# A change to a kernel

A Trainium2 kernel in raw Bass. Each change is traced through the code before it is run; then its result is given, and at the end why.

## The inputs

From the reference program:

~~~python
kernel_name = 'mk_sandwich_d1_jaxref_r8_1482c4'
_drawn_inputs = setup_inputs
def setup_inputs(seed: int=0):
    np.random.seed(seed)
    _w = jnp.asarray
    def _L0_attn_setup():
        import jax, jax.numpy as jnp
        import numpy as np
        B, N, E = (2, 256, 256)
        H, D = (16, 128)
        BASE = 10000.0
        def rope(t, offset=0):
            d = t.shape[-1]
            pos = jnp.arange(t.shape[1], dtype=jnp.float32) + offset
            inv = BASE ** (-jnp.arange(0, d, 2, dtype=jnp.float32) / d)
            ang = pos[:, None] * inv[None, :]
            cos = jnp.cos(ang)[None, :, None, :]
            sin = jnp.sin(ang)[None, :, None, :]
            t1, t2 = (t[..., :d // 2], t[..., d // 2:])
            return jnp.concatenate([t1 * cos - t2 * sin, t2 * cos + t1 * sin], axis=-1)
        key = jax.random.key(seed)
        ks = jax.random.split(key, 6)
        s = lambda k, shape, fan: jax.random.normal(k, shape, jnp.float32) / np.sqrt(fan)
        return {'x': jax.random.normal(ks[0], (B, N, E), jnp.float32), 'Wq': s(ks[1], (H * D, E), E), 'Wkv': s(ks[2], (2 * D, E), E), 'Wkvh': s(ks[3], (2 * H, E), E), 'Wg': s(ks[4], (2 * H, E), E), 'Wout': s(ks[5], (E, H * D), H * D)}
    _L0_attn_in = _L0_attn_setup()
    def _L0_ffn_setup():
        import jax, jax.numpy as jnp
        import numpy as np
        GROUP_SIZE = 64
        def ternary_quant(w_fp32, g=GROUP_SIZE):
            w = w_fp32.astype(jnp.bfloat16)
            w_g = w.reshape(-1, g)
            scale = jnp.clip(jnp.mean(jnp.abs(w_g), axis=-1, keepdims=True), 1e-08, None)
            q = jnp.clip(jnp.round(w_g / scale), -1, 1)
            w_hat = (q * scale).reshape(w.shape)
            return w + jax.lax.stop_gradient(w_hat - w)
        def rms_norm(x):
            eps = jnp.finfo(x.dtype).eps.astype(jnp.float32)
            xf = x.astype(jnp.float32)
            inv = jax.lax.rsqrt(jnp.mean(xf * xf, axis=-1, keepdims=True) + eps)
            return (xf * inv).astype(x.dtype)
        key = jax.random.key(seed)
        k1, k2, k3 = jax.random.split(key, 3)
        B, S, D = (2, 256, 256)
        H = 4 * D
        x = jax.random.normal(k1, (B, S, D), dtype=jnp.float32).astype(jnp.bfloat16)
        w_gate_up = jax.random.normal(k2, (2 * H, D), dtype=jnp.float32) * 0.02
        w_proj = jax.random.normal(k3, (D, H), dtype=jnp.float32) * 0.02
        return {'x': x, 'w_gate_up': w_gate_up, 'w_proj': w_proj}
    _L0_ffn_in = _L0_ffn_setup()
    _d = {'L0_attn_x': _L0_attn_in['x'], 'L0_attn_Wq': _L0_attn_in['Wq'], 'L0_attn_Wkv': _L0_attn_in['Wkv'], 'L0_attn_Wkvh': _L0_attn_in['Wkvh'], 'L0_attn_Wg': _L0_attn_in['Wg'], 'L0_attn_Wout': _L0_attn_in['Wout'], 'L0_ffn_w_gate_up': _L0_ffn_in['w_gate_up'], 'L0_ffn_w_proj': _L0_ffn_in['w_proj']}
    _x0 = _d['L0_attn_x']
    _d['L0_attn_x'] = jax.random.normal(jax.random.fold_in(jax.random.key(seed), 1), (16, 256, 256), dtype=_x0.dtype)
    del _x0
    return _d
def setup_inputs(seed=0):
    import zlib
    import numpy as np
    out = dict(_drawn_inputs(seed))
    spreads = {}
    factors = {}
    for name, (base, spread) in spreads.items():
        noise = np.random.default_rng([zlib.crc32(name.encode()), seed]).standard_normal(out[name].shape)
        drawn = base * np.exp(spread * noise) if base else spread * noise
        out[name] = jnp.asarray(drawn.astype(out[name].dtype))
    for name, factor in factors.items():
        out[name] = (out[name] * factor).astype(out[name].dtype)
    return out
~~~

## The kernel

This version passes the check below. Parts that the changes do not touch are left out, as marked.

~~~python
from contextlib import ExitStack
import numpy as np
import concourse.bass as bass
from concourse import mybir
F32 = mybir.dt.float32
F32R = mybir.dt.float32r
BF16 = mybir.dt.bfloat16
ACT = mybir.ActivationFunctionType
ALU = mybir.AluOpType
AX = mybir.AxisListType
P = 128
BATCH, N, E = 16, 256, 256
H, D = 16, 128
FF = 4 * E
# ... lines 15 to 22 left out
PAIRS = H // HP
# ... lines 24 to 27 left out
LAG = dict(project=0, cos=0, swap=0, key=0, rope=1, score=1, softmax=2, turn=3, value=4, out=5)
DRAIN = LAG["out"] + 3
VH_STEP = 1
FRONT = dict(turn=0, split=0, split_lo=1, keys=1, gates=2, gates_one=2, key_swap=2, key_cos=3, key_sin=3, key_rope=4,
             decay_a=3, decay_b=4, coef=5, weigh=5, sum=5, store=6, made=5, taken=5, turned=6, values_hi=7, values_lo=7, vh=7)
AHEAD = dict(stats_a=3, stats_b=4, invert=5, norm_a=6, norm_b=7)
FIRST = dict(stats_a=0, stats_b=0, invert=0, norm_a=1, norm_b=1, turn=2, split=2, split_lo=3, keys=3, gates=4,
             gates_one=4, key_swap=4, key_cos=5, key_sin=5, key_rope=6, decay_a=5, decay_b=6, coef=6, weigh=6, sum=6,
# ... lines 36 to 47 left out
ROUND = 2 * PAIRS
ROWS_STEP = 1
KH_LEAD = 2
PLACE_DVE = {PAIRS - 6: 0, PAIRS - 4: 1, PAIRS - 2: 2, PAIRS: 3}
PLACE_POOL = {PAIRS: 4, PAIRS + 1: 5}
def sandwich_kernel(nc, x, wq, wkv, wkvh, wg, wout, wgu, wproj, rope, out):
    ctx = ExitStack()
    with ctx:
# ... lines 56 to 60 left out
        wq_hi = sb("wq_hi", [P, ET, H, D], F32R)
        wq_lo = sb("wq_lo", [P, ET, H, D], F32R)
# ... lines 63 to 66 left out
        wo_hi = sb("wo_hi", [P, H, E], F32R)
        wo_lo = sb("wo_lo", [P, H, E], F32R)
        tables = sb("tables", [P, 4, N])
        ident = sb("ident", [P, P])
# ... lines 71 to 80 left out
        vh_col = [sb(f"vh_col{i}", [P, NT, 2 * H]) for i in range(2)]
# ... lines 82 to 99 left out
        q_rot = [carve(HP, N) for _ in range(2)]
        q_cos = [carve(HP, N) for _ in range(2)]
        q_swap = [carve(HP, N) for _ in range(2)]
        kh_all = [carve(HP, N) for _ in range(4)]
# ... lines 104 to 107 left out
        T = [carve(HP, 3 * P) for _ in range(2)]
        k_head = [carve(HP, N) for _ in range(2)]
# ... lines 110 to 112 left out
        gate_e = carve(N)
# ... lines 114 to 116 left out
        kv_cum = [carve(N) for _ in range(2)]
# ... lines 118 to 120 left out
        w_words = [carve(FF // 2) for _ in range(4)]
        w_bf, w_signs, w_other, w_tern = (a.bitcast(BF16) for a in w_words)
        keys_at = used[0]
        keys = [carve(N) for _ in range(2)][::-1]
# ... lines 125 to 130 left out
        QF = 4
        stage_q0 = spare[:, 0:QF * E].rearrange("p (h e) -> p h e", e=E)
        used[0] = w_stage_at
        stage_q1 = carve(H - QF, E)
# ... lines 135 to 140 left out
        w_final = [carve(FF // 2) for _ in range(CHUNKS)]
# ... lines 142 to 145 left out
        hid = [carve(FT, N) for _ in range(2)]
        x2n = [carve(NT, E) for _ in range(2)]
        assert used[0] <= y_at
        used[0] = T_at
        sig = [carve(FC * N) for _ in range(2)]
        zn = [carve(NT, E) for _ in range(2)]
# ... lines 152 to 183 left out
        kh_dram = nc.dram_tensor("kh_rows", [BATCH, H, N], F32, kind="Internal").ap()
        psum = ctx.enter_context(nc.psum_tensor("psum", [P, 8, 512], F32))
        bank = [psum[:, i, :] for i in range(8)]
        Q_BANK, O_BANK, Y_BANK, F_BANK = bank[0], bank[5], bank[6], bank[7]
        S_BANK, PT_BANK = bank[1:3], bank[3:5]
# ... lines 189 to 195 left out
        w_turned, w_hi_done, w_lo_done = sem("w_turned"), sem("w_hi_done"), sem("w_lo_done")
# ... lines 197 to 199 left out
        kg_ready, k_swapped, k_cos_done, k_sin_done, k_ready = (
            sem(k) for k in ("kg_ready", "k_swapped", "k_cos_done", "k_sin_done", "k_ready"))
        gate_exp, gate_one, decay_done, coef_done, kvw_done, cum_done = (
            sem(k) for k in ("gate_exp", "gate_one", "decay_done", "coef_done", "kvw_done", "cum_done"))
# ... lines 204 to 211 left out
        q_ready, q_swapped, q_cosined, q_sined, q_roped = (
            sem(k) for k in ("q_ready", "q_swapped", "q_cosined", "q_sined", "q_roped"))
# ... lines 214 to 219 left out
        wt_rows, wt_in, wt_stored, wt_back = (sem(f"wt_{k}") for k in ("rows", "in", "stored", "back"))
# ... lines 221 to 265 left out
        def chunks_done(c0, of=1):
# ... lines 267 to 289 left out
            for s in range(FDRAIN):
                step(BATCH, s)
        def x2_rows(u, i):
            return x2n[i] if u else xn
        def place_at(g0, s, where):
            if isinstance(g0, int) and g0 + s >= STEPS - PAIRS:
                return where.get(g0 + s - (STEPS - PAIRS))
        def x_tiles(g0):
            return x_batch(g0, NT * E // PAIRS)
# ... lines 299 to 306 stand in the diff
        turns += [(("q", 2 * i), wq_hi, wq_lo) for i in range(H // 2)]
        turns += [(("o", 2 * i), wo_hi, wo_lo) for i in range(H // 2)]
        turns = [(*a, b, max([i + 1 for i in range(n) if turn_banks[i] == b], default=0))
                 for n, (a, b) in enumerate(zip(turns, turn_banks))]
        def turn_target(what, w):
            if what == "kv":
                return w[:, :, :], lambda b: b.rearrange("p (k c) -> p k c", k=ET)
            if what == "hg":
                return w[:, :, 0:4 * H], lambda b: b[:, 0:ET * 4 * H].rearrange("p (k c) -> p k c", k=ET)
# ... lines 316 to 319 left out
        def is_first(g0, s):
            return isinstance(g0, int) and g0 + s == 0
        def later_turns(g0, s):
            if isinstance(g0, int) and g0 == 0 and s + 1 < len(LATER_STEPS):
                return range(LATER_STEPS[s], LATER_STEPS[s + 1])
            return ()
        @block.sync
        def _(sp):
# ... lines 328 to 331 left out
            sp.dma_start(stage_hg[0:2 * H, :], wkvh).then_inc(w_in["hg"], 16)
            sp.dma_start(stage_hg[2 * H:4 * H, :], wg).then_inc(w_in["hg"], 16)
            q_rows = wq.rearrange("(t p) e -> p t e", p=P)
            sp.dma_start(stage_q0, q_rows[:, 0:QF, :]).then_inc(w_in["q0"], 16)
            sp.dma_start(tables[:, :, :], rope).then_inc(tables_in, 16)
            sp.dma_start(X[:, NT:2 * NT, :], tile_rows[:, NT:2 * NT, :]).then_inc(x_second, 16)
            sp.dma_start(stage_q1, q_rows[:, QF:H, :]).then_inc(w_in["q1"], 16)
# ... lines 339 to 345 left out
            def store_kh(c0, par):
                row = kh_flat[bass.ds(address(c0 * (H * N // PAIRS)), H * N)]
                sp.wait_ge(cum_done, c0 + PAIRS)
                sp.dma_start(row.rearrange("(h n) -> h n", n=N), kv_cum[par][0:H, :]).then_inc(kh_stored, 16)
            def spread_kh(g0, p):
                g = g0 + p
                if isinstance(g, int) and not g < STEPS:
                    return
                row = kh_flat[bass.ds(address(g * (H * N // PAIRS)), HP * N)]
                at_least(sp, k_scaled, g - 3)
                if p % PAIRS == 0:
                    sp.wait_ge(kh_stored, g * (16 // PAIRS) + 16)
                elif is_first(g, -1):
                    sp.wait_ge(kh_stored, 16)
                sp.dma_start(kh_all[p % 4], row.rearrange("(h n) -> h n", n=N).partition_broadcast(P))\
                  .then_inc(kh_in[p % 4], 16)
            def batch(g0, par, steps):
                for s in range(steps):
                    if isinstance(g0, int) and g0 == STEPS - PAIRS and s == 0:
                        sp.wait_ge(wt_in, 16 + 16 * CHUNKS)
                        sp.wait_ge(wt_stored, 16 + 16 * CHUNKS)
                        for c in range(CHUNKS):
                            sp.dma_start(w_final[c], tern_dram[c]).then_inc(wt_back, 16)
# ... lines 369 to 375 stand in the diff
                        if c < CHUNKS - ET:
                            o = o.rearrange("p (t e) -> p t e", e=E)
                        sp.dma_start(o, i_).then_inc(wt_rows, 16)
                    if isinstance(g0, int) and g0 == 0 and s == PAIRS - 1:
                        sp.wait_ge(w_turned, len(turns))
                        sp.dma_start(w_stage.rearrange("p (t e) -> p t e", e=E), gu_rows[0]).then_inc(wt_in, 16)
                        sp.dma_start(X[:, half:TILES, :], tile_rows[:, half:TILES, :]).then_inc(x_rest, 16)
                    c0 = chunk_at(g0, s, "next_load")
                    if c0 is not None:
                        rows = rows_flat[bass.ds(address(c0 * (P * FF // ROUND) + P * FF // 2), P * FF)]
                        sp.wait_ge(wt_rows, 16 * CHUNKS)
                        sp.dma_start(w_stage, rows.rearrange("(p f) -> p f", f=FF)).then_inc(wt_in, 16)
                    c0 = chunk_at(g0, s, "store_chunk")
                    if c0 is not None:
                        rows = tern_flat[bass.ds(address(c0 * (P * FF // 2 // ROUND) - P * FF // 4), P * FF // 2)]
# ... lines 391 to 397 stand in the diff
            out_rows = out.rearrange("b (t p) e -> p (b t) e", p=P)
            with sp.Fori(0, BATCH - 3, 2) as u:
                for i in range(2):
                    rows = out_rows[:, bass.ds(address((u + i) * NT), NT), :]
                    sp.wait_ge(res_done, u + i + 1)
                    sp.dma_start(rows, res[i]).then_inc(stored[i], 16)
            sp.wait_ge(res_done, BATCH - 1)
            sp.dma_start(out_rows[:, TILES - 2 * NT:TILES - NT, :], res[0]).then_inc(stored[0], 16)
# ... lines 406 to 411 left out
        def _(pool):
            nc.gpsimd.memset(minus_half[:, :], -0.5).then_inc(zeroed, 1)
            nc.gpsimd.memset(ident[:, :], 0.0).then_inc(zeroed, 1)
# ... lines 415 to 419 left out
            for m in (ident, ident_bf):
# ... lines 421 to 425 left out
            def invert_x(c0):
# ... lines 427 to 430 left out
                nc.gpsimd.tensor_tensor(ln1_minus, ln1_agg[:, :, 0], minus_one, ALU.mult).then_inc(ln1_neg, PAIRS)
# ... lines 432 to 435 left out
                nc.gpsimd.tensor_tensor(ln1_bias, ln1_minus, ln1_rstd, ALU.mult).then_inc(ln1_biased, PAIRS)
            def key_sin(c0):
                pool.wait_ge(k_swapped, c0 + PAIRS)
                nc.gpsimd.tensor_tensor(k_swap, k_swap, sink, ALU.mult).then_inc(k_sin_done, PAIRS)
            def key_rope(c0, par):
                pool.wait_ge(k_sin_done, c0 + PAIRS)
                pool.wait_ge(k_cos_done, c0 + PAIRS)
                at_least(pool, k_scaled, c0 - PAIRS)
                nc.gpsimd.tensor_tensor(keys[par], k_cos, k_swap, ALU.add).then_inc(k_ready, PAIRS)
            def invert_y(c0):
# ... lines 446 to 448 left out
                nc.gpsimd.tensor_tensor(ln2_minus, ln2_agg[:, :, 0], minus_one, ALU.mult).then_inc(ln2_neg, PAIRS)
# ... lines 450 to 453 left out
                nc.gpsimd.tensor_tensor(ln2_bias, ln2_minus, ln2_rstd, ALU.mult).then_inc(ln2_biased, PAIRS)
# ... lines 455 to 458 left out
            def queries_sin(g0, s):
                at = pair_at(g0, s, LAG["rope"])
                if at:
                    g, p, _ = at
                    swap, spread = q_swap[p % 2], sinq.unsqueeze(1).to_broadcast([P, HP, N])
                    pool.wait_ge(q_swapped, g + 1)
                    nc.gpsimd.tensor_tensor(swap, swap, spread, ALU.mult).then_inc(q_sined, 1)
            def queries_add(g0, s):
                at = pair_at(g0, s, LAG["rope"])
                if at:
                    g, p, _ = at
                    pool.wait_ge(q_sined, g + 1)
                    pool.wait_ge(q_cosined, g + 1)
                    at_least(pool, s_ready, (g - 2) * HP + HP)
                    nc.gpsimd.tensor_tensor(q_rot[p % 2], q_cos[p % 2], q_swap[p % 2], ALU.add).then_inc(q_roped, 1)
            def scale_keys(g0, par, s):
                at = pair_at(g0, s, LAG["key"])
                if at:
                    g, p, _ = at
# ... lines 478 to 481 left out
                    nc.gpsimd.tensor_tensor(k_head[p % 2], keys[par].unsqueeze(1).to_broadcast([P, HP, N]), kh_all[p % 4],
                                            ALU.mult).then_inc(k_scaled, 1)
            def normalise(g0, s):
                at = pair_at(g0, s, LAG["softmax"])
                if at:
                    g, p, _ = at
# ... lines 488 to 490 left out
                    nc.gpsimd.tensor_tensor(tb, tb, r.unsqueeze(3).to_broadcast([P, HP, 3, P]), ALU.mult).then_inc(p_ready, 1)
            def weights_scale(g0, s):
                c0 = chunk_at(g0, s, "scale")
                if c0 is not None:
                    pool.wait_ge(wt_summed, chunks_done(c0))
                    nc.gpsimd.tensor_scalar(w_scale, w_sums, 1.0 / GROUP, 1e-8, ALU.mult, ALU.max).then_inc(wt_scaled, ROUND)
                    nc.gpsimd.tensor_scalar(w_half, w_sums, 0.5 / GROUP, 0.5e-8, ALU.mult, ALU.max)\
                        .then_inc(wt_scaled, ROUND)
                    nc.gpsimd.tensor_scalar(w_below, w_sums, -0.5 / GROUP, -0.5e-8, ALU.mult, ALU.min)\
# ... lines 500 to 505 left out
            def invert_x2(u):
# ... lines 507 to 510 left out
                nc.gpsimd.tensor_tensor(x2_minus, x2_agg[:, :, 0], minus_one, ALU.mult).then_inc(x2_neg, 1)
# ... lines 512 to 515 left out
                nc.gpsimd.tensor_tensor(x2_bias, x2_minus, x2_rstd, ALU.mult).then_inc(x2_biased, 1)
            def invert_z(u, i):
# ... lines 518 to 521 left out
                nc.gpsimd.tensor_tensor(z_minus, z_agg[:, :, 0], minus_one, ALU.mult).then_inc(z_neg, 1)
# ... lines 523 to 526 left out
                nc.gpsimd.tensor_tensor(z_bias, z_minus, z_rstd, ALU.mult).then_inc(z_biased, 1)
# ... lines 528 to 539 left out
            def step(u0, s):
# ... lines 541 to 549 left out
                at = unit_at(u0, s, FLAG["out"])
                if at and not last_unit(at[0]):
                    add_x(*at)
                at = unit_at(u0, s, FLAG["z"])
                if at:
                    invert_z(*at)
                at = unit_at(u0, s, FLAG["up"])
                if at:
                    split_hidden(*at, 2)
# ... lines 559 to 565 stand in the diff
                    scale_keys(g0, par, s)
                    c0 = front_at(g0, s, "invert")
                    if c0 is not None:
                        invert_x(c0)
                    c0 = tail_at(g0, s, "invert")
                    if c0 is not None:
                        invert_y(c0)
                    c0 = front_at(g0, s, "key_sin")
                    if c0 is not None:
                        key_sin(c0)
                    c0 = front_at(g0, s, "key_rope")
                    if c0 is not None:
                        key_rope(c0, 1 - par)
                    c0 = tail_at(g0, s, "add")
                    if c0 is not None:
                        residual(c0)
                    weights_scale(g0, s)
                    place_down(g0, s)
                    if first_unit_at(g0, s, "invert"):
                        invert_x2(0)
                    early_unit_step(g0, s, step)
# ... lines 587 to 595 stand in the diff
        def _(pe):
            def three_passes(o, pairs_hi_lo, start=True, stop=True, skip=False):
                passes = [ab for ah, al, bh, bl in pairs_hi_lo for ab in ((ah, bh), (ah, bl), (al, bh))]
                for i, (a, b) in enumerate(passes):
# ... lines 600 to 605 stand in the diff
                at_least(pe, w_lo_done, left)
                came = ("q0" if what[1] < QF else "q1") if kind == "q" else kind
                pe.wait_ge(w_in[came], 32 if kind == "hg" else 16)
                b = bank[b]
                if kind == "kv":
                    blocks = [(b[:, (k * 2 + t) * P:(k * 2 + t + 1) * P], stage_kv[:, t, k * P:(k + 1) * P])
                              for k in range(ET) for t in range(2)]
                elif kind == "hg":
                    blocks = [(b[:, k * 4 * H:(k + 1) * 4 * H], stage_hg[0:4 * H, k * P:(k + 1) * P]) for k in range(ET)]
                elif kind == "q":
                    stage, first = (stage_q0, what[1]) if what[1] < QF else (stage_q1, what[1] - QF)
                    blocks = [(b[:, (k * 2 + j) * P:(k * 2 + j + 1) * P], stage[:, first + j, k * P:(k + 1) * P])
                              for k in range(ET) for j in range(2)]
                else:
                    blocks = [(b[:, (j * ET + t) * P:(j * ET + t + 1) * P],
                               stage_o[:, t, (what[1] + j) * D:(what[1] + j + 1) * D])
                              for j in range(2) for t in range(ET)]
                for o, i_ in blocks:
                    n = i_.shape[0]
                    last = nc.tensor.transpose(o, i_, ident[0:n, 0:n])
                last.then_inc(w_turned, 1)
            def turn_x(c0, par):
                at_least(pe, vh_copied, c0)
                if c0 == 0:
                    for t in range(NT):
                        pe.wait_ge(ln1_done, (t + 1) * (PAIRS // NT))
                        for k in range(ET):
                            last = nc.tensor.transpose(FIRST_BANK[:, k * N + t * P:k * N + (t + 1) * P],
                                                       xn[:, t, k * P:(k + 1) * P], ident[:, :])
# ... lines 635 to 639 left out
                for k in range(ET):
                    for t in range(NT):
                        last = nc.tensor.transpose(F_BANK[:, k * N + t * P:k * N + (t + 1) * P],
                                                   xn[:, t, k * P:(k + 1) * P], ident[:, :])
                last.then_inc(xt_turned, PAIRS)
            def project_keys(c0, par):
                pe.wait_ge(xt_lo_done, c0 + PAIRS)
                xs = [(xt_hi[par][:, k, :], xt_lo[par][:, k, :]) for k in range(ET)]
                three_passes(F_BANK[:, 0:N], [(wkv_hi[:, k, 0:D], wkv_lo[:, k, 0:D], *xs[k]) for k in range(ET)])
                three_passes(F_BANK[:, N:2 * N], [(whg_hi[:, k, :], whg_lo[:, k, :], *xs[k]) for k in range(ET)])\
                    .then_inc(kg_ready, PAIRS)
            def first_keys():
                halves = ((F_BANK[:, 0:N], wkv_hi, wkv_lo, slice(0, D)), (F_BANK[:, N:2 * N], whg_hi, whg_lo, slice(0, P)))
                pe.wait_ge(w_lo_done, 2)
# ... lines 654 to 660 left out
                for o, hi, _, c in halves:
# ... lines 662 to 665 left out
            def project_values(c0, par):
                if c0 > 0:
                    pe.wait_ge(cum_done, c0 + PAIRS)
                b = F_BANK if c0 else FIRST_BANK
# ... lines 670 to 674 left out
            def make_values(c0, par):
                pe.wait_ge(cum_done, c0 + PAIRS)
                three_passes(F_BANK[:, 0:N], [(wkv_hi[:, k, D:2 * D], wkv_lo[:, k, D:2 * D], xt_hi[par][:, k, :],
                                               xt_lo[par][:, k, :]) for k in range(ET)]).then_inc(v_made, PAIRS)
            def turn_values(c0, par):
                pe.wait_ge(v_taken, c0 - PAIRS)
                for t in range(NT):
                    last = nc.tensor.transpose(F_BANK[:, N + t * 2 * H:N + (t + 1) * 2 * H],
                                               kv_cum[par][0:2 * H, t * P:(t + 1) * P], ident[0:2 * H, 0:2 * H])
                last.then_inc(vh_turned, PAIRS)
                for t in range(NT):
                    last = nc.tensor.transpose(F_BANK[:, t * D:(t + 1) * D], v_flat[:, t * P:(t + 1) * P], ident[:, :])
                last.then_inc(v_ready, PAIRS)
            def turn_vh(c0, par):
                pe.wait_ge(cum_done, c0 + PAIRS)
                pe.wait_ge(v_lo_done, c0 + PAIRS)
                for t in range(NT):
                    last = nc.tensor.transpose(F_BANK[:, t * 2 * H:(t + 1) * 2 * H], kv_cum[par][0:2 * H, t * P:(t + 1) * P],
                                               ident[0:2 * H, 0:2 * H])
                last.then_inc(vh_turned, PAIRS)
            def spread_first():
                pe.wait_ge(cum_done, PAIRS)
                for j in range(HP):
                    last = nc.tensor.matmul(S_BANK[0][:, j * N:(j + 1) * N], ident[0:2 * H, j:j + 1].to_broadcast([2 * H, P]),
                                            kv_cum[0][0:2 * H, :], start=True, stop=True, skip_group_check=True)
                last.then_inc(kh_spread, 1)
            def project(g0, par, s):
                at = pair_at(g0, s, LAG["project"])
                if at:
                    g, p, _ = at
                    if p == 0:
                        pe.wait_ge(xt_lo_done, g0 + PAIRS)
                    if g0 == 0:
                        pe.wait_ge(w_lo_done, 3 + p)
                    at_least(pe, q_swapped, g)
                    for j in range(HP):
                        h = p * HP + j
                        last = three_passes(Q_BANK[:, j * N:(j + 1) * N],
                                            [(wq_hi[:, k, h, :], wq_lo[:, k, h, :], xt_hi[par][:, k, :],
                                              xt_lo[par][:, k, :]) for k in range(ET)])
                    last.then_inc(q_ready, 1)
            def score(g0, par, s):
                at = pair_at(g0, s, LAG["score"])
                if at:
                    g, p, _ = at
# ... lines 720 to 722 left out
                    if is_first(g0, g):
                        pe.wait_ge(v_lo_done, PAIRS)
                    for j in range(HP):
                        sj = S_BANK[j]
# ... lines 727 to 731 left out
            def turn(g0, par, s):
                at = pair_at(g0, s, LAG["turn"])
                if at:
                    g, p, _ = at
                    tb = T[p % 2]
                    if isinstance(g0, int) and g == 0:
                        pe.wait_ge(w_lo_done, max(last_turn[3], last_turn[4]))
                    pe.wait_ge(p_ready, g + 1)
                    for j in range(HP):
                        b = PT_BANK[j]
                        at_least(pe, pt_lo_done, head_count(g - 1, j))
                        nc.tensor.transpose(b[:, 0:P], tb[:, j, 2 * P:3 * P], ident[:, :])
                        nc.tensor.transpose(b[:, P:2 * P], tb[:, j, 0:P], ident[:, :])
                        nc.tensor.transpose(b[:, 2 * P:3 * P], tb[:, j, P:2 * P], ident[:, :]).then_inc(pt_ready, 1)
            def value(g0, par, s):
                at = pair_at(g0, s, LAG["value"])
                if at:
# ... lines 749 to 753 left out
                    if isinstance(g0, int) and g == 0:
                        pe.wait_ge(w_lo_done, last_turn[5])
# ... lines 756 to 760 left out
            def project_out(g0, par, s):
                at = pair_at(g0, s, LAG["out"])
                if at:
# ... lines 764 to 767 left out
                    if isinstance(g0, int) and g < H // HP:
                        pe.wait_ge(w_lo_done, len(turns))
# ... lines 770 to 778 left out
            def weights_turn(g0, s):
                c0 = chunk_at(g0, s, "turn")
                if c0 is not None:
                    b = F_BANK.bitcast(BF16)
# ... lines 783 to 787 left out
            def up(u, i, c):
                if c == 0:
                    pe.wait_ge(x2_lo_done, u + 1)
                if u == 0 and c == 0:
                    pe.wait_ge(q_swapped, STEPS)
# ... lines 793 to 808 left out
            def turn_x2(u, i):
# ... lines 810 to 813 left out
                for k in range(ET):
                    for t in range(NT):
                        last = nc.tensor.transpose(F_BANK[:, k * N + t * P:k * N + (t + 1) * P],
                                                   x2_rows(u, i)[:, t, k * P:(k + 1) * P], ident[:, :])
# ... lines 818 to 843 left out
            def step(u0, s):
# ... lines 845 to 856 left out
                        sum_tiles(u, i, range(FC))
                at = unit_at(u0, s, FLAG["up"])
                if at:
                    up(*at, 2)
                at = unit_at(u0, s, FLAG["turn"])
                if at and at[0] > 0:
                    turn_x2(*at)
                at = unit_at(u0, s, FLAG["up"])
                if at:
# ... lines 866 to 875 stand in the diff
                    if c0 is not None:
                        turn_vh(c0, 1 - par)
                    c0 = front_at(g0, s, "keys")
                    if c0 is not None:
                        project_keys(c0, 1 - par)
                    weights_turn(g0, s)
# ... lines 882 to 890 stand in the diff
                        turn_x(c0, 1 - par)
                    c0 = front_at(g0, s, "values")
                    if c0 is not None:
                        project_values(c0, 1 - par)
                    c0 = front_at(g0, s, "made")
                    if c0 is not None:
                        make_values(c0, 1 - par)
                    c0 = front_at(g0, s, "turned")
                    if c0 is not None:
                        turn_values(c0, 1 - par)
                    if first_unit_at(g0, s, "turn"):
                        turn_x2(0, 0)
                    project_out(g0, par, s)
                    if first_unit_at(g0, s, "up"):
# ... lines 905 to 912 stand in the diff
            over_batches(pe, batch)
            over_units(pe, step)
        @block.scalar
        def _(act):
            def weight_hi(i):
                what, hi, _, b, _ = turns[i]
                o, view = turn_target(what, hi)
                act.wait_ge(w_turned, i + 1)
                nc.scalar.activation(o, view(bank[b]), ACT.Copy).then_inc(w_hi_done, 1)
# ... lines 922 to 934 left out
            def split_x(c0, par):
                act.wait_ge(xt_turned, c0 + PAIRS)
                at_least(act, q_ready, c0 - PAIRS)
                nc.scalar.activation(xt_hi[par][:, :, :].rearrange("p k n -> p (k n)"), F_BANK if c0 else FIRST_BANK, ACT.Copy)\
                    .then_inc(xt_hi_done, PAIRS)
            def swap_keys(c0):
                act.wait_ge(gate_one, c0 + PAIRS)
                at_least(act, k_ready, c0)
                nc.scalar.activation(k_swap[0:D // 2, :], F_BANK[D // 2:D, 0:N], ACT.Copy).then_inc(k_swapped, PAIRS // 2)
                nc.scalar.activation(k_swap[D // 2:D, :], F_BANK[0:D // 2, 0:N], ACT.Copy).then_inc(k_swapped, PAIRS // 2)
            def gates(c0):
                act.wait_ge(kg_ready, c0 + PAIRS)
                nc.scalar.activation(F_BANK[2 * H:4 * H, N:2 * N], F_BANK[2 * H:4 * H, N:2 * N], ACT.Exp, scale=-1.0)\
                    .then_inc(gate_exp, PAIRS)
            def copy_first():
                act.wait_ge(kh_spread, 1)
                nc.scalar.activation(kh_all[0].rearrange("p h n -> p (h n)"), S_BANK[0], ACT.Copy).then_inc(kh_in[0], 16)
            def values_hi(c0, par):
                act.wait_ge(v_ready, c0 + PAIRS)
                at_least(act, o_ready, c0 - PAIRS)
                nc.scalar.activation(vals_hi[par][:, :, :].rearrange("p t d -> p (t d)"),
                                     (F_BANK if c0 else FIRST_BANK)[:, 0:N], ACT.Copy)\
                    .then_inc(v_hi_done, PAIRS)
            def take_values(c0):
                act.wait_ge(v_made, c0 - PAIRS)
                at_least(act, v_ready, c0)
                nc.scalar.activation(v_flat, F_BANK[:, 0:N], ACT.Copy).then_inc(v_taken, PAIRS)
# ... lines 962 to 965 left out
            def swap(g0, s):
                at = pair_at(g0, s, LAG["swap"])
                if at:
                    g, p, _ = at
# ... lines 970 to 973 left out
                    nc.scalar.activation(flat[0:half, :], Q_BANK[half:D, :], ACT.Copy)
                    nc.scalar.activation(flat[half:D, :], Q_BANK[0:half, :], ACT.Copy).then_inc(q_swapped, 1)
            def exponent(g0, s):
                at = pair_at(g0, s, LAG["softmax"])
                if at:
                    g, p, _ = at
# ... lines 980 to 988 left out
            def split_pt(g0, par, s):
                at = pair_at(g0, s, LAG["turn"])
                if at:
# ... lines 992 to 996 left out
                    for j in range(HP):
                        h, b = H + p * HP + j, PT_BANK[j]
# ... lines 999 to 1002 left out
            def split_o(g0, s):
                at = pair_at(g0, s, LAG["value"])
                if at:
                    g, p, _ = at
# ... lines 1007 to 1015 left out
            def weights_copy(g0, s):
                c0 = chunk_at(g0, s, "copy")
                if c0 is not None:
                    act.wait_ge(wt_turned, chunks_done(c0))
                    nc.scalar.activation(w_turned_bf.bitcast(BF16), F_BANK.bitcast(BF16), ACT.Copy).then_inc(wt_copied, ROUND)
# ... lines 1021 to 1051 left out
            def split_x2(u, i):
# ... lines 1053 to 1056 left out
                nc.scalar.activation(x2_hi[i][:, :, :].rearrange("p k n -> p (k n)"), F_BANK, ACT.Copy)\
# ... lines 1058 to 1087 left out
            def batch(g0, par, steps):
                for s in range(steps):
# ... lines 1090 to 1094 left out
                    c0 = tail_at(g0, s, "copy")
                    if c0 is not None:
                        copy_y(c0)
                    c0 = front_at(g0, s, "values_hi")
                    if c0 is not None:
                        values_hi(c0, 1 - par)
                    if g0 < STEPS:
                        split_o(g0, s)
                    split_pt(g0, par, s)
# ... lines 1104 to 1109 stand in the diff
                    c0 = front_at(g0, s, "key_swap")
                    if c0 is not None:
                        swap_keys(c0)
                    for t, stage in enumerate(("norm_a", "norm_b")):
                        c0 = tail_at(g0, s, stage)
                        if c0 is not None:
                            norm_y(c0, (t,))
                        c0 = front_at(g0, s, stage)
                        if c0 is not None:
# ... lines 1119 to 1122 left out
                    weights_cast(g0, s)
                    if first_unit_at(g0, s, "norm"):
                        norm_x2(0, 0)
                    if first_unit_at(g0, s, "split"):
                        split_x2(0, 0)
                    if first_unit_at(g0, s, "up"):
                        activate(0, 0, 0)
                    early_unit_step(g0, s, step)
# ... lines 1131 to 1138 stand in the diff
            weight_hi(0)
            norm_x(0, range(NT))
            weight_hi(1)
            split_x(0, 0)
            weight_hi(2)
            gates(0)
            swap_keys(0)
            over_batches(act, batch)
            over_units(act, step)
        @block.vector
        def _(dve):
            nc.vector.memset(whg_hi[:, :, 4 * H:P].bitcast(F32), 0.0).then_inc(ln2_done, PAIRS)
            nc.vector.memset(whg_lo[:, :, 4 * H:P].bitcast(F32), 0.0).then_inc(x1_done, PAIRS)
            nc.vector.memset(ones[:, :], 1.0).then_inc(wt_copied, ROUND)
            nc.vector.memset(gate_mark, 0.0).then_inc(wt_stored, 16)
            def weight_lo(i):
                what, hi, lo, b, _ = turns[i]
                o, view = turn_target(what, lo)
                dve.wait_ge(w_hi_done, i + 1)
                nc.vector.tensor_tensor(o, view(bank[b]), turn_target(what, hi)[0].bitcast(F32), ALU.subtract)\
                    .then_inc(w_lo_done, 1)
# ... lines 1160 to 1171 left out
            def split_x(c0, par):
                dve.wait_ge(xt_hi_done, c0 + PAIRS)
                nc.vector.tensor_tensor(xt_lo[par][:, :, :].rearrange("p k n -> p (k n)"), F_BANK if c0 else FIRST_BANK,
                                        xt_hi[par][:, :, :].rearrange("p k n -> p (k n)").bitcast(F32), ALU.subtract)\
                    .then_inc(xt_lo_done, PAIRS)
            rows = slice(0, 2 * H)
            def keys_cos(c0):
                dve.wait_ge(k_swapped, c0 + PAIRS)
                dve.wait_ge(gate_exp, c0 + PAIRS)
                at_least(dve, k_ready, c0)
                nc.vector.tensor_tensor(k_cos, F_BANK[:, 0:N], cosk, ALU.mult).then_inc(k_cos_done, PAIRS)
            def gates_one(c0):
                dve.wait_ge(gate_exp, c0 + PAIRS)
# ... lines 1185 to 1204 stand in the diff
                dve.wait_ge(kvw_done, c0 + PAIRS)
                at_least(dve, kh_stored, c0 * (16 // PAIRS) - 16)
                nc.vector.tensor_tensor_scan(kv_cum[par][rows, :], ones[rows, :].to_broadcast([2 * H, N]), F_BANK[rows, N:2 * N],
                                             0.0, ALU.mult, ALU.add)\
                    .then_inc(cum_done, PAIRS)
            def values_lo(c0, par):
                dve.wait_ge(v_hi_done, c0 + PAIRS)
                nc.vector.tensor_tensor(vals_lo[par][:, :, :].rearrange("p t d -> p (t d)"), (F_BANK if c0 else FIRST_BANK)[:, 0:N],
                                        vals_hi[par][:, :, :].rearrange("p t d -> p (t d)").bitcast(F32), ALU.subtract)\
                    .then_inc(v_lo_done, PAIRS)
            def copy_vh(c0, par):
# ... lines 1216 to 1219 left out
                nc.vector.tensor_copy(vh_col[par][:, :, :].rearrange("p t h -> p (t h)"), F_BANK[:, first:first + NT * 2 * H])\
# ... lines 1221 to 1229 left out
            def queries_cos(g0, s):
                at = pair_at(g0, s, LAG["cos"])
                if at:
                    g, p, _ = at
                    dve.wait_ge(q_ready, g + 1)
                    at_least(dve, q_roped, g - 1)
                    nc.vector.tensor_tensor(q_cos[p % 2], heads(Q_BANK, N), cosq.unsqueeze(1).to_broadcast([P, HP, N]),
                                            ALU.mult).then_inc(q_cosined, 1)
            def maxima(g0, s, j):
                at = pair_at(g0, s, LAG["score"])
                if at:
                    g, p, _ = at
# ... lines 1242 to 1246 left out
                    nc.vector.tensor_tensor_reduce(tb[:, j, 0:2 * P], S_BANK[j][:, 0:2 * P], mask[:, :], -1.0, -MASKED,
                                                   ALU.add, ALU.min, nmax[p % 4][:, 2 * j:2 * j + 1])
                    nc.vector.tensor_tensor_reduce(tb[:, j, 2 * P:3 * P], S_BANK[j][:, 2 * P:3 * P], mask[:, P:2 * P], -1.0,
                                                   -MASKED, ALU.add, ALU.min, nmax[p % 4][:, 2 * j + 1:2 * j + 2])\
                        .then_inc(s_max, 1)
            def invert_sums(g0, s):
                at = pair_at(g0, s, LAG["softmax"])
                if at:
                    g, p, _ = at
                    dve.wait_ge(p_exp, head_count(g, HP - 1))
                    nc.vector.reciprocal(heads(rinv[p % 4], 2), rsum[p % 4].unsqueeze(2).to_broadcast([P, 2 * HP, 2]))\
                        .then_inc(p_inv, 1)
            def split_pt(g0, par, s, j):
                at = pair_at(g0, s, LAG["turn"])
                if at:
                    g, p, back = at
                    vh, h, b = vh_col[par ^ back], H + p * HP + j, PT_BANK[j]
                    dve.wait_ge(pt_hi_done, head_count(g, j))
                    at_least(dve, o_ready, g - 1)
                    for t, (o, i) in enumerate(((slice(j * N, (j + 1) * N), slice(0, N)),
                                                (slice(HP * N + j * P, HP * N + (j + 1) * P), slice(N, N + P)))):
                        last = nc.vector.scalar_tensor_tensor(pt_lo[p % 2][:, o], b[:, i], vh[:, t, h:h + 1],
                                                              pt_hi[p % 2][:, o].bitcast(F32), ALU.mult, ALU.subtract)
                    last.then_inc(pt_lo_done, 1)
            def split_o(g0, s):
                at = pair_at(g0, s, LAG["value"])
                if at:
                    g, p, _ = at
# ... lines 1275 to 1304 left out
            def weights_sign(g0, s):
                c0 = chunk_at(g0, s, "sign")
                if c0 is not None:
                    dve.wait_ge(wt_decided, chunks_done(c0))
                    nc.vector.tensor_tensor(heads(w_signs, GROUP), heads(w_signs, GROUP), spread_groups(w_scale), ALU.mult)\
# ... lines 1310 to 1328 left out
            def multiply(u, i, c):
# ... lines 1330 to 1334 left out
                nc.vector.tensor_tensor(hid[i][:, tiles, :].rearrange("p f n -> p (f n)"), sig[c % 2], bank[c % 2 * 2 + 1],
                                        ALU.mult).then_inc(h_ready, 1)
# ... lines 1337 to 1352 left out
            def sum_floor(u, i):
                dve.wait_ge(sum_ready, u + 1)
                at_least(dve, z_eps, u - 1)
                nc.vector.tensor_scalar(z_floor[i], O_BANK[:, 0:NT], LN_EPS / FF, LN_EPS * RMS_EPS, ALU.mult, ALU.add)\
# ... lines 1357 to 1375 left out
            def split_x2(u, i):
                dve.wait_ge(x2_hi_done, u + 1)
                nc.vector.tensor_tensor(x2_lo[i][:, :, :].rearrange("p k n -> p (k n)"), F_BANK,
# ... lines 1379 to 1411 left out
            def batch(g0, par, steps):
                if isinstance(g0, int) and g0 == 0:
                    dve.wait_ge(x_second, 16)
                for s in range(steps):
# ... lines 1416 to 1424 left out
                    if c0 is not None:
                        keys_cos(c0)
                    for half, stage in enumerate(("decay_a", "decay_b")):
                        c0 = front_at(g0, s, stage)
                        if c0 is not None:
                            decays(c0, half)
# ... lines 1431 to 1467 left out
                    if not is_first(g0, s):
# ... lines 1469 to 1475 left out
                    if is_first(g0, s - VH_STEP):
# ... lines 1477 to 1480 left out
                    if is_first(g0, s):
                        values_lo(0, 0)
                        weight_lo(LATER)
                    elif is_first(g0, s - 1):
                        for i in range(LATER + 1, LATER_STEPS[2]):
                            weight_lo(i)
                    else:
                        for i in later_turns(g0, s):
# ... lines 1489 to 1491 left out
                        multiply(0, 0, 0)
                    early_unit_step(g0, s, step)
            dve.wait_ge(x_first, 16)
            stats_x(0, range(NT))
            gather_x(0)
            weight_lo(0)
            weight_lo(1)
            split_x(0, 0)
# ... lines 1500 to 1512 stand in the diff
def rope_tables():
    d = np.arange(0, D, 2, dtype=np.float32)
    inv = (ROPE_BASE ** (-d.astype(np.float64) / D)).astype(np.float32)
    ang = (np.arange(N, dtype=np.float32)[None, :] * inv[:, None]).astype(np.float64)
    cos, sin = np.cos(ang), np.sin(ang)
    c, s = np.concatenate([cos, cos]), np.concatenate([-sin, sin])
    return np.stack([c, s, c / np.sqrt(D), s / np.sqrt(D)], axis=1).astype(np.float32)
_INS = ["L0_attn_x", "L0_attn_Wq", "L0_attn_Wkv", "L0_attn_Wkvh", "L0_attn_Wg", "L0_attn_Wout", "L0_ffn_w_gate_up",
# ... lines 1521 to 1531 left out
~~~

## The check

Each version is built for the chip and then run in the instruction-level simulator with its race detector on. The run must end, and the outputs must be finite and agree with the reference within bounds. A version can fail by a data race, a semaphore race, a deadlock, NaN or inf, wrong values, a read of memory that it has not written, or a refusal by the build. The simulator fills memory that was never written with NaN and refuses most reads of bytes that still belong to an earlier tile.

## Change 1, to the kernel above

~~~diff
--- before.py
+++ after.py
@@ -299,8 +299,8 @@
         def x_batch(u, size=NT * E):
             flat = X[:, :, :].rearrange("p t e -> p (t e)")
             return flat[:, bass.ds(u * size, NT * E)].rearrange("p (t e) -> p t e", e=E)
-        turn_banks = (0, 1, 3, 4, 5, 6, 3, 4, 5, 6, 3, 4, 5, 6, 5, 6, 5, 6)
-        LATER, LATER_STEPS = 2 + QF // 2, (4, 7, 11, 14, 17, 18)
+        turn_banks = (0, 1, 3, 4, 5, 6, 3, 4, 5, 6, 3, 4, 5, 6, 3, 5, 6, 6)
+        LATER, LATER_STEPS = 2 + QF // 2, (4, 7, 11, 15, 17, 18)
         FIRST_BANK = S_BANK[1]
         last_turn = {b: max(i for i, other in enumerate(turn_banks) if other == b) + 1 for b in turn_banks}
         turns = [("kv", wkv_hi, wkv_lo), ("hg", whg_hi, whg_lo)]
@@ -369,7 +369,8 @@
                     c0 = front_at(g0, s, "store")
                     if c0 is not None:
                         store_kh(c0, 1 - par)
-                    spread_kh(g0, s + KH_LEAD)
+                    if not is_first(g0, s) and not is_first(g0, s - 1):
+                        spread_kh(g0, s + KH_LEAD)
                     if isinstance(g0, int) and g0 == 0 and s >= ROWS_STEP and s < ROWS_STEP + CHUNKS:
                         c = min(1 + s - ROWS_STEP, CHUNKS - 1)
                         o, i_ = rows_dram[1 + s - ROWS_STEP], pr_rows[c - (CHUNKS - ET)] if c >= CHUNKS - ET else gu_rows[c]
@@ -391,7 +392,7 @@
                         sp.wait_ge(wt_copied, chunks_done(c0) + ROUND)
                         sp.dma_start(rows.rearrange("(p f) -> p f", f=FF // 2), w_turned_bf).then_inc(wt_stored, 16)
             store_kh(0, 0)
-            for p in range(1, KH_LEAD):
+            for p in range(1, KH_LEAD + 2):
                 spread_kh(0, p)
             sp.dma_start(X[:, 2 * NT:half, :], tile_rows[:, 2 * NT:half, :]).then_inc(x_half, 16)
             over_batches(sp, batch)
@@ -559,7 +560,10 @@
                     split_hidden(*at, 3)
             def batch(g0, par, steps):
                 for s in range(steps):
-                    if not is_first(g0, s - 1):
+                    if is_first(g0, s - 1) or is_first(g0, s - 2):
+                        queries_sin(g0, s + 1)
+                        queries_add(g0, s + 1)
+                    elif not is_first(g0, s - 3):
                         queries_sin(g0, s)
                         queries_add(g0, s)
                     normalise(g0, s)
@@ -587,9 +591,9 @@
             invert_x(0)
             pool.wait_ge(tables_in, 16)
             key_sin(0)
-            key_rope(0, 0)
             queries_sin(0, LAG["rope"])
             queries_add(0, LAG["rope"])
+            key_rope(0, 0)
             over_batches(pool, batch)
             over_units(pool, step)
         @block.tensor
@@ -600,6 +604,9 @@
                     last = nc.tensor.matmul(o, a, b, start=start and i == 0, stop=stop and i == len(passes) - 1,
                                             skip_group_check=skip)
                 return last
+            def keep_busy(b, count):
+                for _ in range(count):
+                    nc.tensor.transpose(b[:, 0:P], ident[:, :], ident[:, :])
             def turn_weight(i):
                 what, _, _, b, left = turns[i]
                 kind = what if isinstance(what, str) else what[0]
@@ -866,10 +873,16 @@
                     up(*at, 3)
             def batch(g0, par, steps):
                 for s in range(steps):
+                    if is_first(g0, s - 3):
+                        project(g0, par, s)
                     turn(g0, par, s)
                     value(g0, par, s)
-                    project(g0, par, s)
+                    if not is_first(g0, s - 3):
+                        project(g0, par, s)
                     score(g0, par, s)
+                    if is_first(g0, s - 3):
+                        for i in later_turns(g0, s):
+                            turn_weight(i)
                     if is_first(g0, s - VH_STEP):
                         turn_vh(0, 0)
                     c0 = front_at(g0, s, "vh_late")
@@ -882,9 +895,12 @@
                     if is_first(g0, s):
                         turn_weight(3)
                         project_values(0, 0)
-                    for i in later_turns(g0, s):
-                        turn_weight(i)
+                    if not is_first(g0, s - 3):
+                        for i in later_turns(g0, s):
+                            turn_weight(i)
                     if is_first(g0, s):
+                        pe.wait_ge(q_swapped, 1)
+                        keep_busy(Q_BANK, 12)
                         spread_first()
                     c0 = front_at(g0, s, "turn")
                     if c0 is not None:
@@ -905,8 +921,11 @@
                         up(0, 0, 0)
                     early_unit_step(g0, s, step)
             pe.wait_ge(consts, 3)
+            keep_busy(F_BANK, 9)
             turn_weight(0)
+            keep_busy(F_BANK, 2)
             turn_weight(1)
+            keep_busy(F_BANK, 4)
             turn_x(0, 0)
             turn_weight(2)
             first_keys()
@@ -1104,6 +1123,9 @@
                     if g0 == STEPS:
                         split_o(g0, s)
                     swap(g0, s)
+                    if not is_first(g0, s) and not is_first(g0, s - 1):
+                        for i in later_turns(g0, s):
+                            weight_hi(i)
                     c0 = front_at(g0, s, "split")
                     if c0 is not None:
                         split_x(c0, 1 - par)
@@ -1131,8 +1153,9 @@
                     if is_first(g0, s):
                         weight_hi(3)
                         values_hi(0, 0)
-                    for i in later_turns(g0, s):
-                        weight_hi(i)
+                    if is_first(g0, s) or is_first(g0, s - 1):
+                        for i in later_turns(g0, s):
+                            weight_hi(i)
                     if is_first(g0, s):
                         copy_first()
                     weights_copy(g0, s)
@@ -1185,20 +1208,24 @@
                 at_least(dve, decay_done, c0)
                 nc.vector.tensor_scalar(gate_e[rows, :], F_BANK[2 * H:4 * H, N:2 * N], 1.0, None, ALU.add)\
                     .then_inc(gate_one, PAIRS)
+            def decay_rows(c0):
+                return F_BANK[2 * H:4 * H, N:2 * N] if c0 else S_BANK[0][2 * H:4 * H, 0:N]
             def decays(c0, half):
                 tokens = slice(half * P, (half + 1) * P)
                 dve.wait_ge(gate_one, c0 + PAIRS)
                 if half == 0:
-                    dve.wait_ge(k_swapped, c0 + PAIRS)
-                nc.vector.reciprocal(F_BANK[2 * H:4 * H, N:2 * N][:, tokens], gate_e[rows, tokens])\
-                    .then_inc(decay_done, PAIRS // 2)
+                    if c0 == 0:
+                        dve.wait_ge(w_lo_done, 2)
+                    else:
+                        dve.wait_ge(k_swapped, c0 + PAIRS)
+                nc.vector.reciprocal(decay_rows(c0)[:, tokens], gate_e[rows, tokens]).then_inc(decay_done, PAIRS // 2)
             def coefs(c0):
                 dve.wait_ge(decay_done, c0 + PAIRS)
                 nc.vector.tensor_tensor_scan(coef[rows, :], ones[2 * H:4 * H, :].to_broadcast([2 * H, N]),
-                                             F_BANK[2 * H:4 * H, N:2 * N], 1.0, ALU.mult, ALU.mult)\
-                    .then_inc(coef_done, PAIRS)
+                                             decay_rows(c0), 1.0, ALU.mult, ALU.mult).then_inc(coef_done, PAIRS)
             def weigh_kv(c0):
                 dve.wait_ge(coef_done, c0 + PAIRS)
+                dve.wait_ge(k_swapped, c0 + PAIRS)
                 nc.vector.tensor_tensor(F_BANK[rows, N + 1:2 * N], F_BANK[rows, N + 1:2 * N], coef[rows, 0:N - 1], ALU.mult)\
                     .then_inc(kvw_done, PAIRS)
             def sum_kv(c0, par):
@@ -1500,13 +1527,13 @@
             weight_lo(2)
             gates_one(0)
             dve.wait_ge(tables_in, 16)
+            decays(0, 0)
             queries_cos(0, 0)
-            keys_cos(0)
-            decays(0, 0)
             decays(0, 1)
             coefs(0)
             weigh_kv(0)
             sum_kv(0, 0)
+            keys_cos(0)
             weight_lo(3)
             over_batches(dve, batch)
             over_units(dve, step)
~~~

### Trace

1. The hunks, in order.
   - `turn_banks` tail 14..17 goes from 5,6,5,6 to 3,5,6,6, and `LATER_STEPS` from (4,7,11,14,17,18) to (4,7,11,15,17,18).
   - SP: the batch loop skips `spread_kh` at steps 0 and 1. The prologue issues p = 1, 2, 3 before the `x_half` DMA.
   - Pool: pairs 1 and 2 of `queries_sin/add` run one step earlier, and step 3 skips them. `key_rope(0, 0)` moves behind the queries of pair 0.
   - PE: `keep_busy` writes F_BANK (bank 7) and Q_BANK (bank 0). At step 3 `project` precedes `turn`, and the later turns follow `score`.
   - ACT: from step 2 on, `weight_hi` runs right after `swap`.
   - DVE: the decays of chunk 0 go to S_BANK[0] (bank 1) partitions 32:64. `weigh_kv` waits for `k_swapped`, and `keys_cos(0)` moves behind `sum_kv`.

2. Turn table. There are 18 turns: 0 kv, 1 hg, 2..9 q, 10..17 o. The new `later_turns` give step 0: 4-6; step 1: 7-10; step 2: 11-14; step 3: 15, 16; step 4: 17. Every index occurs once. DVE matches: step 0 does `weight_lo(LATER)`, which is 4; step 1 does `range(LATER + 1, LATER_STEPS[2])`, which is 5..10; step 2 does 11..14. The `left` values are turn 14 (bank 3) 11, turn 15 (bank 5) 13, turn 16 (bank 6) 14 and turn 17 (bank 6) 17. `at_least(pe, w_lo_done, left)` therefore protects each earlier use of the bank.

3. Does turn 14 in bank 3 collide with the attention `turn`, which uses PT_BANK = banks 3 and 4? `turn` of pair 0 runs at step 3 behind `pe.wait_ge(w_lo_done, max(last_turn[3], last_turn[4]))`, now max(15, 12) = 15. `weight_lo(14)` is DVE's last item of step 2 and needs only `weight_hi(14)`, ACT step 2. `value` at step 4 waits for `last_turn[5]` = 16, met by DVE step 3. `project_out` of pair 0 at step 5 waits for 18. The table recomputes every guard.

4. Can ACT's earlier `weight_hi` deadlock?
   - Step 2: ACT waits for `w_turned` 15. PE issues `project(2)`, `score(1)`, turns 11-14, then `turn_x` for the next chunk. ACT's `split_x` comes after `weight_hi`, so the orders agree.
   - Step 3: ACT wants 17 before the work that follows. PE emits 15 and 16 right after `score`, before `project_keys` (FIRST keys = 3). That hunk supplies the order.
   - Step 4: ACT wants 18 before its gates (FIRST gates = 4). PE reaches turn 17 after `turn`, `value`, `project`, `score`; `keys` belonged to step 3. Turn 17 needs `w_lo_done` 17, which is `weight_lo(16)` on DVE at step 3. `gates_one` of step 4 waits for ACT, but turn 17 does not need it. No cycle in the printed lines.

5. PE step 3 with `project` first: it waits for `q_swapped` 3 (ACT step 2) and `w_lo_done` 6. ACT's `split_pt` of pair 0 precedes `swap(3)`, and the transposes it needs follow `project(3)` without needing `swap(3)`. `p_ready` 1 comes from Pool step 2. This closes.

6. Pool queries.
   - Step 0: `queries_sin(g0, 0)` has pair -1, hence nothing. The prologue does pair 0, step 1 pair 1, step 2 pair 2, step 3 none, step 4 pair 3. Each pair is served once.
   - Pair 2 overwrites `q_rot[0]`, with `at_least(pool, s_ready, (g - 2) * HP + HP)` covering `score(0)`, issued at PE step 1.
   - Could Pool step 1 block itself? It needs `q_swapped` 2, hence PE `project(1)`, which needs `q_swapped` 1 and the end of PE step 0. Step 0 needs `cum_done`, from the DVE prologue. `score(0)` needs `k_scaled` 1, Pool step 0. Step 2 needs `project(2)`, which PE issues before `score(1)`; `score(1)` needs Pool step 1 only. `normalise(0)` comes after the queries of pair 2, and `swap(2)` does not depend on it in the lines shown. Lines 1090-1094 on ACT and most of 1416-1475 on DVE are left out.

7. `key_rope(0, 0)` later on Pool: the queries before it need `q_swapped` 1 and `q_cosined` 1. DVE's `queries_cos(0, 0)` needs PE `project(0)` at step 0, which waits for no key result. `keys_cos` needs `k_swapped` and `gate_exp` from the ACT prologue. No circle.

8. SP: p = 1 waits for `kh_stored` 16, and p = 2, 3 follow on the same sequencer, so the row is stored. `k_scaled` thresholds are -2, -1, 0. Destinations `kh_all[1..3]` and their semaphores are distinct. Between the old and new positions stood only the `x_half` issue and step 1's row DMA, issued after p = 3; no wait is removed in the printed lines. p = 4 comes at step 2 with `k_scaled` at least 1, after the reader of `kh_all[0]`.

9. `keep_busy`. `pe.wait_ge(consts, 3)` stands before the first call, so `ident` is ready. F_BANK then has no reader until `first_keys`, a later PE write, and nothing reads the dummy data. The operands are 128 by 128 fp32 into fp32 PSUM, like the existing transposes. In Q_BANK, the write follows `pe.wait_ge(q_swapped, 1)`. Does that cover DVE's `queries_cos`? `project(1)` overwrites the same bank behind `at_least(pe, q_swapped, g)`, among other waits; the start of `swap` (970-973), where it would order itself behind the cosine read, is left out. The order can also be obtained elsewhere only after `spread_first`, so this one rests on the unseen line.

10. Chunk 0 decays in bank 1, partitions 32:64. Bank 1 earlier held turn 1, read by `weight_hi(1)` and `weight_lo(1)`; `dve.wait_ge(w_lo_done, 2)` follows both. The two halves write tokens 0:128 and 128:256, and `coefs` waits for `decay_done` 8 before reading all 256, so nothing unwritten is read. PE next writes bank 1 in `spread_first`, behind `cum_done`, downstream of `coefs`. The Trainium skill's PSUM page makes bank by quadrant the collision unit; nobody else uses bank 1 then. `weigh_kv` writes F_BANK, which ACT's `swap_keys` reads, and the added `k_swapped` wait replaces the one taken from the decays.

11. `keys_cos(0)` now reads F_BANK[:, 0:N] after `cum_done`. `turn_vh(0, 0)` at PE step 1 overwrites its first 64 columns, and `cum_done` no longer implies the read is over. But `score(0)` precedes `turn_vh` on PE and needs the scaled keys, hence `k_ready` and `pool.wait_ge(k_cos_done, c0 + PAIRS)`. Also `turn_vh` has `pe.wait_ge(v_lo_done, c0 + PAIRS)`, raised by `values_lo`, behind `keys_cos` on DVE, whose queue is strict FIFO by the skill's PSUM page. Ordered.

12. Weighing: banks, thresholds and queue orders all follow the edits. The riskiest new access is `keys_cos(0)` against `turn_vh`, closed by `pe.wait_ge(v_lo_done, c0 + PAIRS)`; next is `keep_busy(Q_BANK, 12)`, partly on an unseen line. The forecast is that the version passes.

Verdict before the run: it passes the check (chance of passing: 85 in 100).

### Result

The version passed the check. It also gave the right result on a Trainium2 chip.

## Why change 1 passed

A near version failed with a data race:

~~~text
PsumBankConflict: PSUM bank conflict (core 0): DVE READ(psum) and the earlier Activation READ(psum) both use PSUM bank 7, partitions 0-31, and nothing orders them: the earlier instruction is Activation instruction #9 and engine DVE is only synchronized with Activation instructions through #7.
Prior Instruction I-12054 : ACT Activation out=[dt.float32@arena_set+992512:[[15360, 64], [1, 256]]] in=[dt.float32@psum_set+3584:[[4096, 64], [1, 256]], 0, 1, 0] func=ActivationFunctionType.Copy  update:S[k_swapped]+=4
[cut]
~~~

From that version to this one:

~~~diff
--- before.py
+++ after.py
@@ -1226,4 +1226,5 @@
             def weigh_kv(c0):
                 dve.wait_ge(coef_done, c0 + PAIRS)
+                dve.wait_ge(k_swapped, c0 + PAIRS)
                 nc.vector.tensor_tensor(F_BANK[rows, N + 1:2 * N], F_BANK[rows, N + 1:2 * N], coef[rows, 0:N - 1], ALU.mult)\
                     .then_inc(kvw_done, PAIRS)
~~~

The change takes away both `k_swapped` waits that stood ahead of `weigh_kv(0)` on DVE. `decays(0, 0)` now does `dve.wait_ge(w_lo_done, 2)` for chunk 0, because its reciprocal moved to `S_BANK[0]`, and `keys_cos(0)`, which also waits for `k_swapped`, now follows `sum_kv(0, 0)`. Yet `weigh_kv` still reads and writes `F_BANK[rows, N + 1:2 * N]`, which is bank 7, partitions 0-31, while ACT's second `swap_keys` copy reads `F_BANK[0:D // 2, 0:N]`. The columns differ, but the quadrant and bank are the same.

The Trainium skill's PSUM page says that two engines on one bank and quadrant collide, two reads included. The code keeps them apart with the added `dve.wait_ge(k_swapped, c0 + PAIRS)` in `weigh_kv`: each copy adds `PAIRS // 2`, so the wait for `c0 + PAIRS` covers both.

The near version lacked only that line. Its message names the ACT read of 64 partitions from bank 7 with `k_swapped` += 4, and a DVE read on partitions 0-31. The DVE instruction is cut off, but `weigh_kv(0)` is the first instruction in DVE's printed prologue that touches bank 7 on partitions 0-31, and the added wait stands there. In the kernel before the change, the waits in `keys_cos(0)` and `decays(0, 0)` protected the same read.

The trace in hindsight. The forecast was right. Step 10 decided it: it saw that `weigh_kv` needs the moved `k_swapped` wait, though the last step ranked `keys_cos(0)` as riskier. At least two statements are false. Step 4 says that at step 4 "ACT wants 18 before its gates". `swap_keys` waits for `gate_one`, which needs `gates` of the same chunk and step, and no `gates` call is printed between the start of the printed ACT step and `swap_keys`, so `gates` must stand in the left-out lines 1090-1094, ahead of `swap` and `weight_hi`; that closes no cycle. Step 8 says "stood only the `x_half` issue and step 1's row DMA" between the old and new positions; the old p = 3 was issued at step 1 ahead of that row DMA, so the DMA was not between. Step 6's "`score(0)` needs `k_scaled` 1" and the first reason of step 11 rest on left-out waits; step 11's `v_lo_done` reason is printed. Step 9 admits that the Q_BANK order rests on unseen lines. The pass shows that this order held in that run; the start of `swap` stays unprinted.

To carry over. When an access moves to another PSUM bank and its wait is dropped or replaced, or a waiting instruction is moved later, check that every later instruction on that engine that still touches the old bank and quadrant, reads against reads included, still has a wait at it or ahead of it that covers the other engine's access.
